# A change to a kernel

A Trainium2 kernel in raw Bass. Each change is traced through the code before it is run; then its result is given, and at the end why.

## The inputs

From the reference program:

~~~python
kernel_name = 'mk_adj_ffn_d4_adj_r2_1bdf22'
~~~

The reference program's inputs, by name, type and shape:

~~~text
x: float32 [16, 512, 128]
adj: int32 [16, 512, 512]
nodemask: float32 [16, 512]
L0_gnn_W: float32 [128, 128]
L0_gnn_a: float32 [256, 1]
L0_ffn_W_in: float32 [128, 644]
L0_ffn_conv_w: float32 [384, 4]
L0_ffn_conv_b: float32 [384]
L0_ffn_dt_bias: float32 [4]
L0_ffn_A_log: float32 [4]
L0_ffn_D: float32 [4]
L0_ffn_norm_w: float32 [256]
L0_ffn_W_out: float32 [256, 128]
L0_ffn_W_lin: float32 [128, 128]
L0_ffn_b_lin: float32 [128]
L1_gnn_W: float32 [128, 128]
L1_gnn_a: float32 [256, 1]
L1_ffn_router_w: float32 [8, 128]
L1_ffn_w1: float32 [8, 128, 128]
L1_ffn_b1: float32 [8, 128]
L1_ffn_w2: float32 [8, 128, 128]
L1_ffn_b2: float32 [8, 128]
L2_gnn_W: float32 [128, 128]
L2_gnn_a: float32 [256, 1]
L2_ffn_Wg: float32 [128, 8]
L2_ffn_bg: float32 [8]
L2_ffn_W1: float32 [8, 128, 512]
L2_ffn_b1: float32 [8, 512]
L2_ffn_W2: float32 [8, 512, 128]
L2_ffn_b2: float32 [8, 128]
L3_gnn_W: float32 [128, 128]
L3_gnn_b: float32 [128]
L3_gnn_a: float32 [4, 64]
L3_ffn_Wr: float32 [128, 8]
L3_ffn_br: float32 [8]
L3_ffn_ln_g: float32 [8, 128]
L3_ffn_ln_b: float32 [8, 128]
L3_ffn_W1: float32 [8, 128, 512]
L3_ffn_b1: float32 [8, 512]
L3_ffn_W2: float32 [8, 512, 128]
L3_ffn_b2: float32 [8, 128]
~~~

## The kernel

This version passes the check below. Parts that the changes do not touch are left out, as marked.

~~~python
import numpy as np
import concourse.bass as bass
from concourse import mybir
from contextlib import ExitStack
F32 = mybir.dt.float32
F32R = mybir.dt.float32r
BF16 = mybir.dt.bfloat16
I32 = mybir.dt.int32
U32 = mybir.dt.uint32
ALU = mybir.AluOpType
ACT = mybir.ActivationFunctionType
AX = mybir.AxisListType
B, N, D = 16, 512, 128
P = 128
R = N // P
PAIRS = B // 2
E = 8
LN_EPS = 1e-5
SLOPE = 0.2
MASKED = -float(2 ** 53)
def pairs(eng, body):
    body(0)
    with eng.Fori(1, PAIRS - 1) as pair:
        body(pair)
    body(PAIRS - 1)
def wait(eng, sem, value):
    if isinstance(value, int) and value <= 0:
        return
    eng.wait_ge(sem, value)
def layer_semaphores(nc, ctx, name):
# ... lines 31 to 34 left out
    def sem(n):
        made.append(nc.alloc_semaphore(name=f"{name}_{n}"))
        return made[-1]
    ctx.callback(clear)
    return sem
def alone(eng, passed):
    eng.sem_inc(passed, 1)
class Chain:
    def __init__(self, eng, sem, per_pair):
        self.eng, self.sem, self.per_pair = eng, sem, per_pair
        self.base, self.count, self.before = 0, 0, 0
    def pair(self, pair):
        self.base, self.count = pair * self.per_pair + self.before, 0
    def end_pair(self):
        assert self.count == self.per_pair, f"chain {self.count}"
    def link(self, ins):
        self.count += 1
        ins.then_inc(self.sem, 1)
# ... lines 53 to 61 stand in the diff
            return ctx.enter_context(nc.sbuf_tensor(f"{name}_{n}", shape, dt))
# ... lines 63 to 118 stand in the diff
            if load:
                x_in, adj, nm = load
                x_v = x_in.rearrange("b (r p) d -> p (b r) d", p=P)
                adj_v = adj.rearrange("b (r p) j -> p (b r) j", p=P)
# ... lines 123 to 129 stand in the diff
                    sp.dma_start(bias_row[:, r, :], bias.partition_broadcast(P)).then_inc(w_loaded, 16)
            if load:
                sp.dma_start(nm_sb[:, :], nm).then_inc(w_loaded, 16)
                def load_adj(pair, half):
# ... lines 134 to 147 stand in the diff
                        load_adj(pair, half)
                for half in range(2):
                    store_mask(PAIRS - 1, half)
# ... lines 151 to 198 stand in the diff
                act.wait_ge(xT_ready, 2 * pair + half + 1)
                nc.scalar.copy(xT[:, half, :], ps_xT[:, :]).then_inc(xT_copied, 1)
# ... lines 201 to 260 stand in the diff
                if load:
                    dve.wait_ge(x_loaded[0], 16)
                    if not (isinstance(pair, int) and pair == 0):
# ... lines 264 to 485 stand in the diff
    NG = E * HC
    LAG = 2
    LATE = LAG + 1
    unit = NG // 8
    S_TRANSPOSE, S_LOGITS, S_TOP, S_TANH, S_COMBINE_W, S_COMB_T, S_COMB_SPLIT = [unit * k for k in range(7)]
    S_OUT = LATE + 2
    S_UPDATE = S_OUT + 1
    S_STATS, S_NORM, S_NORM2 = unit + 1, 5 * unit, 7 * unit
    Hs = F32R if split_h else F32
    HR = 2 if split_h else 4
    ctx = ExitStack()
    with ctx:
        def sb(n, shape, dt=F32):
            return ctx.enter_context(nc.sbuf_tensor(f"{name}_{n}", shape, dt))
        def pb(n):
            return ctx.enter_context(nc.psum_tensor(f"{name}_{n}", [P, 512], F32))
        sem = layer_semaphores(nc, ctx, name)
# ... lines 503 to 511 left out
        with ExitStack() as setup:
            def ssb(n, shape, dt=F32):
                return setup.enter_context(nc.sbuf_tensor(f"{name}_{n}", shape, dt))
# ... lines 515 to 519 left out
            small_loaded, staged = sem("small_loaded"), [sem("staged0"), sem("staged1")]
            split_done, scaled, bias_mm, zeroed, w2_high = [sem(n) for n in ("w_split", "scaled", "bias_mm", "zeroed", "w2_high")]
            with nc.Block() as block:
# ... lines 523 to 528 left out
                def _(sp):
                    for dst, src in small:
                        sp.dma_start(dst, src).then_inc(small_loaded, 16)
                    for e in range(E):
                        wait(sp, split_done, 2 * e - 1)
                        sp.dma_start(stage[:, 0, :], w1[e]).then_inc(staged[0], 16)
                        wait(sp, split_done, 2 * e)
# ... lines 536 to 543 left out
                def _(dve):
# ... lines 545 to 548 left out
                    for e in range(E):
# ... lines 550 to 561 left out
                        if split_h:
                            nc.vector.tensor_copy(w2v, stage[:, 1, :]).then_inc(w2_high, 1)
                            dve.wait_ge(w2_high, e + 1)
                            nc.vector.tensor_tensor(w2l[:, e, :, :].rearrange("p c d -> p (c d)"), stage[:, 1, :],
                                                    w2v.bitcast(F32), ALU.subtract).then_inc(split_done, 1)
# ... lines 567 to 581 left out
        stats, aggr, rstd = sb("stats", [P, 2, R, 6]), sb("aggr", [P, 2, R, 2]), sb("rstd", [P, 2, R])
        xn = sb("xn", [P, 2, R, P])
        xT = sb("xT", [P, N])
# ... lines 585 to 604 left out
        ps_w, ps_xT, ps_small, ps_out = pb("ps_w"), pb("ps_xT"), pb("ps_small"), pb("ps_out")
        stats_ready, rstd_ready, xn_ready = sem("stats_ready"), sem("rstd_ready"), sem("xn_ready")
        stats2_ready, rstd2_ready, xn2_ready = sem("stats2_ready"), sem("rstd2_ready"), sem("xn2_ready")
        xT_ready, xT_copied = sem("xT_ready"), sem("xT_copied")
# ... lines 609 to 612 left out
        out_ready, x_done = sem("out_ready"), sem("x_done")
        dve_chain, pool_chain = sem("dve_chain"), sem("pool_chain")
        def steps(pair, half):
            first = isinstance(pair, int) and pair == 0 and half == 0
# ... lines 617 to 626 left out
            def rstd_of(pair, half):
                b = 2 * pair + half
                pool.wait_ge(stats_ready, b + 1)
                chain.link(nc.gpsimd.tensor_tensor(rstd[:, half, :], aggr[:, half, :, 1], env["eps"][:, :], ALU.add))
                nc.gpsimd.tensor_tensor(rstd[:, half, :], rstd[:, half, :], env["minus_half"][:, :], ALU.pow)\
                  .then_inc(rstd_ready, 1)
# ... lines 633 to 641 left out
                chain.link(nc.gpsimd.tensor_tensor(rstd2[:, :], aggr2[:, :, 1], env["eps"][:, :], ALU.add))
# ... lines 643 to 745 left out
            def normalize(pair, half):
                b = 2 * pair + half
                dve.wait_ge(rstd_ready, b + 1)
                wait(dve, xT_ready, b - 1)
                for r in range(R):
                    ins = nc.vector.tensor_scalar(xn[:, half, r, :], X[:, bass.ds(b * N + r * D, D)],
                                                  aggr[:, half, r, 0:1], rstd[:, half, r:r + 1], ALU.subtract, ALU.mult)
                ins.then_inc(xn_ready, 1)
# ... lines 754 to 979 left out
def mamba_layer(nc, env, name, w_in, conv_w, conv_b, dt_bias, a_log, d_skip, norm_w, w_out_t, w_lin, b_lin):
    X, ident = env["X"], env["ident"]
    INNER, STATE, HEADS, HEAD, TAPS = 256, 64, 4, 64, 4
# ... lines 983 to 985 left out
    PAD = 4
    RH = R * HEADS
    ctx = ExitStack()
    with ctx:
        def sb(n, shape, dt=F32):
            return ctx.enter_context(nc.sbuf_tensor(f"{name}_{n}", shape, dt))
        def pb(n):
            return ctx.enter_context(nc.psum_tensor(f"{name}_{n}", [P, 512], F32))
        sem = layer_semaphores(nc, ctx, name)
# ... lines 995 to 1010 left out
            zeros = ssb("zeros", [P, PAD])
# ... lines 1012 to 1066 left out
        stats, aggr, rstd = sb("stats", [P, 2, R, 6]), sb("aggr", [P, 2, R, 2]), sb("rstd", [P, 2, R])
        xn = sb("xn", [P, 2, R, P])
        xT = sb("xT", [P, N])
# ... lines 1070 to 1076 left out
        rest, exp_rest = sb("rest", [P, RH]), sb("exp_rest", [P, RH])
# ... lines 1078 to 1090 left out
        ps_bc, ps_c1, ps_c2, ps_s, ps_small, ps_c3 = [pb(n) for n in ("ps_bc", "ps_c1", "ps_c2", "ps_s", "ps_small", "ps_c3")]
# ... lines 1092 to 1102 left out
            def body(pair):
                for half in range(2):
                    first = isinstance(pair, int) and pair == 0 and half == 0
                    last = isinstance(pair, int) and pair == PAIRS - 1 and half == 1
                    nxt = (pair, 1) if half == 0 else (pair + 1, 0)
                    for r in range(R):
                        body_of(pair, half, r, first, last, nxt)
# ... lines 1110 to 1113 left out
            def rstd_of(pair, half):
                b = 2 * pair + half
                pool.wait_ge(stats_ready, b + 1)
                chain.link(nc.gpsimd.tensor_tensor(rstd[:, half, :], aggr[:, half, :, 1], env["eps"][:, :], ALU.add))
                nc.gpsimd.tensor_tensor(rstd[:, half, :], rstd[:, half, :], env["minus_half"][:, :], ALU.pow)\
                  .then_inc(rstd_ready, 1)
# ... lines 1120 to 1152 left out
            def body(pair):
                chain.pair(pair)
                inner(pair)
                if not (isinstance(pair, int) and pair == PAIRS - 1):
                    chain.end_pair()
# ... lines 1158 to 1160 left out
            def copy_xT(b):
                act.wait_ge(f_ready, b * FU + 1)
                wait(act, x_split, b)
                wait(act, f_ready, (b - 1) * FU + FU)
                nc.scalar.copy(xT[:, :], ps_f[0][:, :]).then_inc(f_read, 1)
# ... lines 1166 to 1401 left out
            def body(pair):
                chain.pair(pair)
                inner(pair)
                if not (isinstance(pair, int) and pair == PAIRS - 1):
                    chain.end_pair()
# ... lines 1407 to 1410 left out
        def _(pe):
# ... lines 1412 to 1506 left out
            def step(pair, half, r, first, last, nxt):
# ... lines 1508 to 1526 left out
def build(nc, a, out, layers=range(8), only_load=None):
    ctx = ExitStack()
    with ctx:
        X = ctx.enter_context(nc.sbuf_tensor("X", [P, B * N], F32))
        ident = ctx.enter_context(nc.sbuf_tensor("ident", [P, P], F32))
        minus_half = ctx.enter_context(nc.sbuf_tensor("minus_half", [P, R], F32))
        ident_zero, ident_done = (ctx.enter_context(nc.semaphore(n)) for n in ("ident_zero", "ident_done"))
        dve_passed, pool_passed = (ctx.enter_context(nc.semaphore(n)) for n in ("dve_passed", "pool_passed"))
        out_stored = ctx.enter_context(nc.semaphore("out_stored"))
        mask_dram = nc.dram_tensor("mask_dram", [B, P, R * N], BF16, kind="Internal").ap()
        eps = ctx.enter_context(nc.sbuf_tensor("eps", [P, R], F32))
        env = {"X": X, "ident": ident, "minus_half": minus_half, "eps": eps, "mask_dram": mask_dram,
               "dve_passed": dve_passed, "pool_passed": pool_passed}
        with nc.Block() as block:
            @block.gpsimd
            def _(pool):
                nc.gpsimd.memset(minus_half[:, :], -0.5)
                nc.gpsimd.memset(eps[:, :], LN_EPS)
                nc.gpsimd.memset(ident[:, :], 0.0).then_inc(ident_zero, 1)
# ... lines 1546 to 1551 left out
        else:
            gnn_layer(nc, env, "g0", a["L0_gnn_W"], a["L0_gnn_Wt"], a["L0_gnn_A"], 1, elu=True,
                      node_mask=True, load=(a["x"], a["adj"], a["nodemask"]))
# ... lines 1555 to 1574 left out
        with nc.Block() as block:
            @block.sync
            def _(sp):
                out_v = out.rearrange("b (r p) d -> p (b r) d", p=P)
                sp.dma_start(out_v, X[:, :].rearrange("p (t d) -> p t d", d=D)).then_inc(out_stored, 16)
                sp.wait_ge(out_stored, 16)
def _layout(inputs):
    arrays = {k: np.ascontiguousarray(v) for k, v in inputs.items()}
    arrays["nodemask"] = np.ascontiguousarray(inputs["nodemask"].reshape(B * R, P).T)
    for l in range(4):
        w, a = arrays.pop(f"L{l}_gnn_W"), arrays.pop(f"L{l}_gnn_a")
        if l >= 2:
            w = w.T
# ... lines 1588 to 1597 stand in the diff
    arrays["L0_ffn_conv_w"] = np.ascontiguousarray(arrays["L0_ffn_conv_w"].T)
    arrays["L0_ffn_W_out_t"] = np.ascontiguousarray(arrays.pop("L0_ffn_W_out").T)
    arrays["L1_ffn_router_w"] = np.ascontiguousarray(arrays["L1_ffn_router_w"].T)
    for l in (1, 2, 3):
        name = f"L{l}_ffn_b1"
        arrays[name] = np.ascontiguousarray(arrays[name].reshape(-1, P).T)
        arrays[f"L{l}_ffn_b2"] = np.ascontiguousarray(arrays[f"L{l}_ffn_b2"].T)
    for name in ("L3_ffn_ln_g", "L3_ffn_ln_b"):
        arrays[name] = np.ascontiguousarray(arrays[name].T)
# ... lines 1607 to 1618 left out
~~~

## The check

Each version is built for the chip and then run in the instruction-level simulator with its race detector on. The run must end, and the outputs must be finite and agree with the reference within bounds. A version can fail by a data race, a semaphore race, a deadlock, NaN or inf, wrong values, a read of memory that it has not written, or a refusal by the build. The simulator fills memory that was never written with NaN and refuses most reads of bytes that still belong to an earlier tile. The race detector takes semaphore waits and drains, with what follows from them, as order. Queue order serves between TensorE's matmuls and transposes, except in the row-tile case below; on another engine it does not order a compute instruction's write after an earlier compute instruction's read, whatever the distance. It also counts as data races, when nothing orders them, two engines on one PSUM bank and 32-partition quadrant, reads included; two matmuls from different row tiles of one tiling mode into one bank and quadrant; and two Pool instructions in which different Q7 cores both read or both write the same 16 partitions, the cores being counted from each operand's start partition. A wait on an engine's compute instruction covers its earlier compute instructions. Most reads of SBUF or PSUM bytes last written under another tensor's name are refused, padding included.

## Change 1, to the kernel above

~~~diff
--- before.py
+++ after.py
@@ -53,9 +53,15 @@
         self.eng.wait_ge(self.sem, self.base + self.count)
     def end_prologue(self):
         self.before, self.count = self.count, 0
-def gnn_layer(nc, env, name, w, wt, a_cols, heads, elu=False, node_mask=None, bias=None, load=None):
+def gnn_layer(nc, env, name, w, wt, a_pad, heads, elu=False, node_mask=None, bias=None, load=None):
     X, ident, mask_dram = env["X"], env["ident"], env["mask_dram"]
     C = D // heads
+    T = heads * R
+    Z_AT, LEAKY_AT, COPY_AT, ATTEND_AT = 5, 4, -1, -2
+    STATS_AT, NORM_AT, XT_AT, ROWS_AT, SPLIT_AT, SIDES_AT, WH_AT = 12, 11, 10, 9, 8, 7, 2
+    MASK_AT = 7
+    FINISH_AT, ELU_AT, UPDATE_AT = -(T + 2), -(T + 3), -(T + 4)
+    TAIL = T + 4
     ctx = ExitStack()
     with ctx:
         def sb(n, shape, dt=F32):
@@ -63,56 +69,70 @@
         def pb(n):
             return ctx.enter_context(nc.psum_tensor(f"{name}_{n}", [P, 512], F32))
         sem = layer_semaphores(nc, ctx, name)
-        w_sb, wt_sb, a_sb = sb("w", [P, D]), sb("wt", [P, D]), sb("a", [P, 2 * heads])
-        wa = sb("wa", [P, 2 * heads])
-        wt_bc = sb("wt_bc", [P, heads, P])
-        stats, aggr = sb("stats", [P, 2, R, 6]), sb("aggr", [P, 2, R, 2])
-        rstd = sb("rstd", [P, 2, R])
+        w_sb, wt_sb, a_sb = sb("w", [P, D]), sb("wt", [P, D]), sb("a", [P, P])
+        wa = sb("wa", [P, P])
+        st_const = sb("st_const", [P, 1])
+        row_lo, row_hi = sb("row_lo", [P, 1]), sb("row_hi", [P, 1])
+        head_lo, head_hi = sb("head_lo", [P, heads]), sb("head_hi", [P, heads])
+        stats, aggr, rstd = sb("stats", [P, 2, R, 6]), sb("aggr", [P, 2, R, 2]), sb("rstd", [P, 2, R])
         xn = sb("xn", [P, 2, R, P])
         xT = sb("xT", [P, 2, N])
         wh = sb("wh", [P, 2, R, D])
-        s_col = sb("s_col", [P, 2, R, heads])
-        tm = sb("tm", [P, 2, R, N])
-        tmax = sb("tmax", [P, 2, R])
-        z_max, top = sb("z_max", [P, R]), sb("top", [P, R])
-        c1, c2 = sb("c1", [P, 2, R]), sb("c2", [P, 2, R])
-        e1, e2 = sb("e1", [P, 2, N]), sb("e2", [P, 2, N])
-        prob = sb("prob", [P, 2, N])
-        probT = sb("probT", [P, 2, R, P])
-        rowsum = sb("rowsum", [P, 2, R, heads])
-        rinv = sb("rinv", [P, R, heads])
+        rows = sb("rows", [P, N], F32R)
+        lhs, rhs = sb("lhs", [P, 2, heads, N], F32R), sb("rhs", [P, 2, N], F32R)
+        score = sb("score", [P, 2, R, N])
+        z_max, z_low, neg_top = sb("z_max", [P, 2, R]), sb("z_low", [P, R]), sb("neg_top", [P, 2, R])
+        prob, probT = sb("prob", [P, R, N]), sb("probT", [P, R, R, P])
+        rowsum, rinv = sb("rowsum", [P, 2, R, heads]), sb("rinv", [P, R, heads])
         att = sb("att", [P, 2, N])
         neg, eneg = sb("neg", [P, N]), sb("eneg", [P, N])
+        mask = sb("mask", [P, 2, R * N], BF16)
         if bias is not None:
-            bias_col = sb("bias_col", [P, 1])
-            bias_lhs = sb("bias_lhs", [P, P])
-            bias_row = sb("bias_row", [P, R, D])
-            st_const = sb("st_const", [P, 2 * heads])
-            s_const = sb("s_const", [P, heads])
-        mask = sb("mask", [P, 2, R * N], BF16)
+            bias_col, bias_row = sb("bias_col", [P, 1]), sb("bias_row", [P, R, D])
         if load:
-            adj_in = sb("adj_in", [P, 2, R, N], I32)
-            nm_sb = sb("nm", [P, B * R])
-        ps_xT, ps_wh, ps_s, ps_out = pb("ps_xT"), pb("ps_wh"), pb("ps_s"), pb("ps_out")
-        ps_t = [pb(f"ps_t{i}") for i in range(2)]
+            adj_in, nm_sb = sb("adj_in", [P, 2, R, N], I32), sb("nm", [P, B * R])
+        ps_xT, ps_wh = pb("ps_xT"), pb("ps_wh")
+        ps_out = [pb(f"ps_out{i}") for i in range(2)]
+        ps_z = [pb(f"ps_z{i}") for i in range(2)]
         ps_pT = [pb(f"ps_pT{i}") for i in range(2)]
-        w_loaded, wa_done, wa_copied, setup_done = sem("w_loaded"), sem("wa_done"), sem("wa_copied"), sem("setup_done")
+        w_loaded, wa_done, wa_copied, consts = [sem(n) for n in ("w_loaded", "wa_done", "wa_copied", "consts")]
         stats_ready, rstd_ready, xn_ready = sem("stats_ready"), sem("rstd_ready"), sem("xn_ready")
-        xT_ready, xT_copied = sem("xT_ready"), sem("xT_copied")
-        wh_ready, wh_copied = sem("wh_ready"), sem("wh_copied")
-        t_ready, bias_ready, exps_ready = sem("t_ready"), sem("bias_ready"), sem("exps_ready")
-        prob_ready, pT_ready, pT_copied = sem("prob_ready"), sem("pT_ready"), sem("pT_copied")
-        out_done, out_used, neg_ready, eneg_ready = sem("out_done"), sem("out_used"), sem("neg_ready"), sem("eneg_ready")
-        att_ready, x_done = sem("att_ready"), sem("x_done")
+        xT_ready, xT_copied, wh_ready, wh_copied = [sem(n) for n in ("xT_ready", "xT_copied", "wh_ready", "wh_copied")]
+        rows_ready, rows_split, sides_ready = sem("rows_ready"), sem("rows_split"), sem("sides_ready")
+        z_ready, scored, leaky_done, top_ready = sem("z_ready"), sem("scored"), sem("leaky_done"), sem("top_ready")
+        prob_ready, pT_ready, pT_copied, out_done = [sem(n) for n in ("prob_ready", "pT_ready", "pT_copied", "out_done")]
+        out_used, neg_ready, eneg_ready, att_ready, x_done = [
+            sem(n) for n in ("out_used", "neg_ready", "eneg_ready", "att_ready", "x_done")]
         dve_chain, pool_chain = sem("dve_chain"), sem("pool_chain")
         if load:
-            x_loaded = [sem("x_loaded0"), sem("x_loaded1")]
-            adj_loaded = [sem("adj_loaded0"), sem("adj_loaded1")]
-            mask_done = sem("mask_done")
-            mask_stored = [sem("mask_stored0"), sem("mask_stored1")]
+            x_loaded, adj_loaded = [sem("x_loaded0"), sem("x_loaded1")], [sem("adj_loaded0"), sem("adj_loaded1")]
+            mask_done, mask_stored = sem("mask_done"), [sem("mask_stored0"), sem("mask_stored1")]
         else:
             mask_loaded = [sem("mask_loaded0"), sem("mask_loaded1")]
-            half_free = sem("half_free")
+        def tile_at(pair, half, k, ahead):
+            turn, rest = divmod(half * T + k + ahead, 2 * T)
+            if isinstance(pair, int) and not 0 <= pair + turn < PAIRS:
+                return None
+            return pair + turn, rest // T, rest % T // R, rest % R
+        def graph_at(pair, half, k, ahead):
+            t = tile_at(pair, half, k, ahead)
+            return t[:2] if t and t[2:] == (0, 0) else None
+        def tile_number(pair, half, h, r):
+            return (2 * pair + half) * T + h * R + r
+        def walk(eng, step):
+            before = -(-STATS_AT // T)
+            for k in range(-before * T, 0):
+                step(0, 0, k)
+            for k in range(2 * T):
+                step(0, k // T, k % T)
+            with eng.Fori(1, PAIRS - 2) as pair:
+                for k in range(2 * T):
+                    step(pair, k // T, k % T)
+            for pair in (PAIRS - 2, PAIRS - 1):
+                for k in range(2 * T):
+                    step(pair, k // T, k % T)
+            for k in range(TAIL - T + 1):
+                step(PAIRS, 0, k)
         block = ctx.enter_context(nc.Block())
         @block.sync
         def _(sp):
@@ -123,7 +143,7 @@
                 sp.dma_start(X[:, 0:2 * N].rearrange("p (t d) -> p t d", d=D), x_v[:, 0:2 * R, :]).then_inc(x_loaded[0], 16)
             sp.dma_start(w_sb[:, :], w).then_inc(w_loaded, 16)
             sp.dma_start(wt_sb[:, :], wt).then_inc(w_loaded, 16)
-            sp.dma_start(a_sb[:, :], a_cols).then_inc(w_loaded, 16)
+            sp.dma_start(a_sb[:, :], a_pad).then_inc(w_loaded, 16)
             if bias is not None:
                 sp.dma_start(bias_col[:, :], bias.rearrange("(p o) -> p o", o=1)).then_inc(w_loaded, 16)
                 for r in range(R):
@@ -134,14 +154,14 @@
                     wait(sp, mask_done, 2 * pair + half - 1)
                     sp.dma_start(adj_in[:, half, :, :], adj_v[:, bass.ds((2 * pair + half) * R, R), :])\
                       .then_inc(adj_loaded[half], 16)
-                load_adj(0, 0)
-                load_adj(0, 1)
-                sp.dma_start(X[:, 2 * N:B * N].rearrange("p (t d) -> p t d", d=D), x_v[:, 2 * R:, :]).then_inc(x_loaded[1], 16)
                 def store_mask(pair, half):
                     b = 2 * pair + half
                     sp.wait_ge(mask_done, b + 1)
                     sp.dma_start(mask_dram[bass.ds(b, 1)].rearrange("b p n -> p (b n)"), mask[:, half, :])\
                       .then_inc(mask_stored[half], 16)
+                load_adj(0, 0)
+                load_adj(0, 1)
+                sp.dma_start(X[:, 2 * N:B * N].rearrange("p (t d) -> p t d", d=D), x_v[:, 2 * R:, :]).then_inc(x_loaded[1], 16)
                 with sp.Fori(1, PAIRS) as pair:
                     for half in range(2):
                         store_mask(pair - 1, half)
@@ -151,48 +171,62 @@
                 for half in range(2):
                     sp.wait_ge(mask_stored[half], 16 * PAIRS)
             else:
-                with sp.Fori(0, PAIRS) as pair:
-                    for half in range(2):
-                        b = 2 * pair + half
-                        sp.wait_ge(half_free, b + 1)
-                        sp.dma_start(mask[:, half, :], mask_dram[bass.ds(b, 1)].rearrange("b p n -> p (b n)"))\
-                          .then_inc(mask_loaded[half], 16)
+                def load_mask(pair, half):
+                    wait(sp, scored, (2 * pair + half - 1) * T)
+                    sp.dma_start(mask[:, half, :], mask_dram[bass.ds(2 * pair + half, 1)].rearrange("b p n -> p (b n)"))\
+                      .then_inc(mask_loaded[half], 16)
+                load_mask(0, 0)
+                load_mask(0, 1)
+                with sp.Fori(1, PAIRS) as pair:
+                    load_mask(pair, 0)
+                    load_mask(pair, 1)
         n_loads = 16 * (3 + (1 + R if bias is not None else 0) + (1 if load else 0))
         @block.gpsimd
         def _(pool):
             def rstd_of(pair, half):
                 b = 2 * pair + half
                 pool.wait_ge(stats_ready, b + 1)
-                chain.link(nc.gpsimd.tensor_tensor(rstd[:, half, :], aggr[:, half, :, 1], env["eps"][:, :], ALU.add))
+                nc.gpsimd.tensor_tensor(rstd[:, half, :], aggr[:, half, :, 1], env["eps"][:, :], ALU.add)\
+                  .then_inc(pool_chain, 1)
+                pool.wait_ge(pool_chain, b + 1)
                 nc.gpsimd.tensor_tensor(rstd[:, half, :], rstd[:, half, :], env["minus_half"][:, :], ALU.pow)\
                   .then_inc(rstd_ready, 1)
+            def sides(pair, half):
+                b = 2 * pair + half
+                pool.wait_ge(rows_split, 3 * b + 3)
+                alone(pool, env["pool_passed"])
+                wait(pool, z_ready, (b - 1) * T)
+                alone(pool, env["pool_passed"])
+                for h in range(heads):
+                    nc.gpsimd.tensor_scalar(lhs[:, half, h, :], rows[:, :].bitcast(F32), head_lo[:, h:h + 1], head_hi[:, h:h + 1],
+                                            ALU.mult, ALU.add)
+                nc.gpsimd.tensor_scalar(rhs[:, half, :], rows[:, :].bitcast(F32), row_hi[:, :], row_lo[:, :], ALU.mult, ALU.add)\
+                    .then_inc(sides_ready, 1)
             def residual(pair, half):
                 b = 2 * pair + half
-                pool.wait_ge(att_ready, b + 1)
-                if bias is not None:
-                    chain.link(nc.gpsimd.tensor_tensor(att[:, half, :], att[:, half, :],
-                                                       bias_row[:, :, :].rearrange("p r d -> p (r d)"), ALU.add))
+                pool.wait_ge(out_used if bias is None else att_ready, b + 1)
                 alone(pool, env["pool_passed"])
                 nc.gpsimd.tensor_tensor(X[:, bass.ts(b, N)], X[:, bass.ts(b, N)], att[:, half, :], ALU.add)\
-                  .then_inc(x_done, 1)
-            chain = Chain(pool, pool_chain, 0)
-            if bias is not None:
-                pool.wait_ge(w_loaded, n_loads)
-            rstd_of(0, 0)
-            rstd_of(0, 1)
-            chain.end_prologue()
-            chain.per_pair = 4 if bias is not None else 2
-            def body(pair):
-                last = isinstance(pair, int) and pair == PAIRS - 1
-                chain.pair(pair)
-                for half in range(2):
-                    if not last:
-                        rstd_of(pair + 1, half)
-                    if not elu:
-                        residual(pair, half)
-                if not last:
-                    chain.end_pair()
-            pairs(pool, body)
+                    .then_inc(x_done, 1)
+            nc.gpsimd.memset(row_lo[0:64, :], 1.0)
+            nc.gpsimd.memset(row_lo[64:P, :], 0.0)
+            nc.gpsimd.memset(row_hi[0:64, :], 0.0)
+            nc.gpsimd.memset(row_hi[64:P, :], 1.0)
+            nc.gpsimd.memset(head_hi[0:64, :], 0.0)
+            nc.gpsimd.memset(head_lo[64:P, :], 0.0).then_inc(consts, 1)
+            pool.wait_ge(consts, 1)
+            nc.gpsimd.tensor_tensor(head_lo[0:64, :], ident[0:64, 0:heads], ident[0:64, 32:32 + heads], ALU.add)
+            nc.gpsimd.tensor_tensor(head_hi[64:P, :], ident[64:P, 64:64 + heads], ident[64:P, 96:96 + heads], ALU.add)\
+                .then_inc(consts, 1)
+            pool.wait_ge(consts, 2)
+            def step(pair, half, k):
+                if g := graph_at(pair, half, k, STATS_AT):
+                    rstd_of(*g)
+                if g := graph_at(pair, half, k, SIDES_AT):
+                    sides(*g)
+                if not elu and (g := graph_at(pair, half, k, UPDATE_AT)):
+                    residual(*g)
+            walk(pool, step)
         @block.scalar
         def _(act):
             def copy_xT(pair, half):
@@ -201,60 +235,43 @@
             def copy_wh(pair, half):
                 b = 2 * pair + half
                 act.wait_ge(wh_ready, b + 1)
-                wait(act, bias_ready, heads * (b - 1))
-                nc.scalar.copy(wh[:, half, :, :].rearrange("p r d -> p (r d)"), ps_wh[:, :])
-                nc.scalar.copy(s_col[:, half, :, :].rearrange("p r h -> p (r h)"), ps_s[:, 0:R * heads])\
-                  .then_inc(wh_copied, 1)
-            def exps(unit, u2, r):
+                wait(act, out_done, (b - 1) * T)
+                nc.scalar.copy(wh[:, half, :, :].rearrange("p r d -> p (r d)"), ps_wh[:, :]).then_inc(wh_copied, 1)
+            def exp(pair, half, h, r):
+                n = tile_number(pair, half, h, r)
                 if r == 0:
-                    act.wait_ge(bias_ready, unit + 1)
-                wait(act, prob_ready, unit * R + r - 1)
-                nc.scalar.activation(e1[:, r % 2, :], tm[:, u2, r, :], ACT.Exp, bias=c1[:, u2, r:r + 1])
-                nc.scalar.activation(e2[:, r % 2, :], tm[:, u2, r, :], ACT.Exp, bias=c2[:, u2, r:r + 1], scale=SLOPE)\
-                  .then_inc(exps_ready, 1)
-            def copy_pT(unit, r):
-                n = unit * R + r
+                    act.wait_ge(top_ready, (2 * pair + half) * heads + h + 1)
+                wait(act, pT_ready, n - R + 1)
+                if h == 0 and r == 0:
+                    wait(act, out_used, 2 * pair + half - 1)
+                nc.scalar.activation(prob[:, r, :], score[:, (half * heads + h) % 2, r, :], ACT.Exp,
+                                     bias=neg_top[:, (half * heads + h) % 2, r:r + 1],
+                                     accum_out=rowsum[:, half, r, h:h + 1]).then_inc(prob_ready, 1)
+            def copy_pT(pair, half, h, r):
+                n = tile_number(pair, half, h, r)
                 act.wait_ge(pT_ready, n + 1)
-                wait(act, out_done, n - 1)
-                nc.scalar.copy(probT[:, r % 2, :, :].rearrange("p c i -> p (c i)"), ps_pT[r % 2][:, :])\
-                  .then_inc(pT_copied, 1)
-            def elu_exp(b):
-                act.wait_ge(neg_ready, b + 1)
+                wait(act, out_done, n - R + 1)
+                nc.scalar.copy(probT[:, r, :, :].rearrange("p c i -> p (c i)"), ps_pT[r % 2][:, :]).then_inc(pT_copied, 1)
+            def elu_exp(pair, half):
+                act.wait_ge(neg_ready, 2 * pair + half + 1)
                 nc.scalar.activation(eneg[:, :], neg[:, :], ACT.Exp).then_inc(eneg_ready, 1)
             act.wait_ge(wa_done, 1)
-            nc.scalar.copy(wa[:, :], ps_s[:, 0:2 * heads]).then_inc(wa_copied, 1)
-            copy_xT(0, 0)
-            copy_wh(0, 0)
-            def body(pair):
-                first = isinstance(pair, int) and pair == 0
-                last = isinstance(pair, int) and pair == PAIRS - 1
-                for half in range(2):
-                    b = 2 * pair + half
-                    following = (pair, 1) if half == 0 else (pair + 1, 0)
-                    for h in range(heads):
-                        unit = b * heads + h
-                        u2 = (half * heads + h) % 2
-                        ahead = h == heads - 1 and not (last and half == 1)
-                        if ahead:
-                            copy_xT(*following)
-                        exps(unit, u2, 0)
-                        exps(unit, u2, 1)
-                        if ahead:
-                            copy_wh(*following)
-                        if elu and h == 0 and not (first and half == 0):
-                            elu_exp(b - 1)
-                        copy_pT(unit, 0)
-                        exps(unit, u2, 2)
-                        copy_pT(unit, 1)
-                        exps(unit, u2, 3)
-                        copy_pT(unit, 2)
-                        copy_pT(unit, 3)
-            pairs(act, body)
-            if elu:
-                elu_exp(B - 1)
+            nc.scalar.copy(wa[:, :], ps_wh[:, 0:P]).then_inc(wa_copied, 1)
+            nc.scalar.copy(st_const[:, :], ps_wh[:, P:P + 1]).then_inc(wa_copied, 1)
+            def step(pair, half, k):
+                if g := graph_at(pair, half, k, XT_AT):
+                    copy_xT(*g)
+                if t := tile_at(pair, half, k, 0):
+                    exp(*t)
+                if g := graph_at(pair, half, k, WH_AT):
+                    copy_wh(*g)
+                if t := tile_at(pair, half, k, COPY_AT):
+                    copy_pT(*t)
+                if elu and (g := graph_at(pair, half, k, ELU_AT)):
+                    elu_exp(*g)
+            walk(act, step)
         @block.vector
         def _(dve):
-            chain = Chain(dve, dve_chain, 0)
             def graph_stats(pair, half):
                 b = 2 * pair + half
                 wait(dve, xn_ready, b - 1)
@@ -264,222 +281,184 @@
                         dve.wait_ge(x_loaded[1], 16)
                 for r in range(R):
                     ins = nc.vector.bn_stats(stats[:, half, r, :], X[:, bass.ds(b * N + r * D, D)])
-                chain.link(ins)
+                ins.then_inc(dve_chain, 1)
+                dve.wait_ge(dve_chain, b + 1)
                 alone(dve, env["dve_passed"])
                 for r in range(R):
                     ins = nc.vector.bn_aggr(aggr[:, half, r, :], stats[:, half, r, :])
                 ins.then_inc(stats_ready, 1)
+            def normalize(pair, half):
+                b = 2 * pair + half
+                dve.wait_ge(rstd_ready, b + 1)
+                wait(dve, xT_ready, b - 1)
+                for r in range(R):
+                    ins = nc.vector.tensor_scalar(xn[:, half, r, :], X[:, bass.ds(b * N + r * D, D)],
+                                                  aggr[:, half, r, 0:1], rstd[:, half, r:r + 1], ALU.subtract, ALU.mult)
+                ins.then_inc(xn_ready, 1)
             def make_mask(pair, half):
                 dve.wait_ge(adj_loaded[half], 16 * (pair + 1))
                 wait(dve, mask_stored[half], 16 * pair)
                 nc.vector.tensor_scalar(mask[:, half, :], adj_in[:, half, :, :].rearrange("p r j -> p (r j)"),
                                         0.0, MASKED, ALU.is_le, ALU.mult).then_inc(mask_done, 1)
-            def normalize(pair, half):
-                b = 2 * pair + half
-                dve.wait_ge(rstd_ready, b + 1)
-                wait(dve, xT_ready, b - 1)
-                for r in range(R):
-                    ins = nc.vector.tensor_scalar(xn[:, half, r, :], X[:, bass.ds(b * N + r * D, D)],
-                                                  aggr[:, half, r, 0:1], rstd[:, half, r:r + 1], ALU.subtract, ALU.mult)
-                ins.then_inc(xn_ready, 1)
+            def split_rows(pair, half):
+                b = 2 * pair + half
+                dve.wait_ge(rows_ready, b + 1)
+                wait(dve, sides_ready, b)
+                nc.vector.tensor_scalar(rows[:, :], ps_xT[:, :], st_const[:, :], None, ALU.add).then_inc(rows_split, 1)
+                dve.wait_ge(rows_split, 3 * b + 1)
+                for q in (32, 96):
+                    nc.vector.scalar_tensor_tensor(rows[q:q + 32, :], ps_xT[q:q + 32, :], st_const[q:q + 32, :],
+                                                   rows[q:q + 32, :].bitcast(F32), ALU.add, ALU.subtract)\
+                        .then_inc(rows_split, 1)
             def scores(pair, half, h, r):
-                b = 2 * pair + half
-                unit = b * heads + h
-                u2 = (half * heads + h) % 2
-                if r == 0:
-                    dve.wait_ge(t_ready, unit + 1)
+                n = tile_number(pair, half, h, r)
+                dve.wait_ge(z_ready, n + 1)
                 if h == 0 and r == 0:
                     if load:
-                        dve.wait_ge(mask_done, b + 1)
+                        dve.wait_ge(mask_done, 2 * pair + half + 1)
                     else:
                         dve.wait_ge(mask_loaded[half], 16 * (pair + 1))
-                if r == 0:
-                    alone(dve, env["dve_passed"])
-                ins = nc.vector.tensor_tensor_reduce(out=tm[:, u2, r, :], in0=ps_t[u2][:, :],
-                                                     in1=mask[:, half, r * N:(r + 1) * N],
-                                                     scale=1.0, scalar=-3.0e38, op0=ALU.add, op1=ALU.max,
-                                                     accum_out=tmax[:, u2, r:r + 1])
-                return ins
-            def shifts(pair, half, h, ins):
-                b = 2 * pair + half
+                wait(dve, prob_ready, n - 2 * R + 1)
+                alone(dve, env["dve_passed"])
                 u2 = (half * heads + h) % 2
-                chain.link(ins)
-                dve.wait_ge(wh_copied, b + 1)
-                s = s_col[:, half, :, h]
-                if bias is not None:
-                    chain.link(nc.vector.tensor_scalar(s, s, s_const[:, h:h + 1], None, ALU.add))
-                chain.link(nc.vector.tensor_tensor(z_max[:, :], tmax[:, u2, :], s, ALU.add))
-                chain.link(nc.vector.scalar_tensor_tensor(top[:, :], z_max[:, :], SLOPE, z_max[:, :], ALU.mult, ALU.max))
-                ins = nc.vector.tensor_tensor(c1[:, u2, :], s, top[:, :], ALU.subtract)
-                if not load and h == heads - 1:
-                    ins.then_inc(half_free, 1)
-                nc.vector.scalar_tensor_tensor(c2[:, u2, :], s, SLOPE, top[:, :], ALU.mult, ALU.subtract)\
-                  .then_inc(bias_ready, 1)
-            def probs(pair, half, h, r):
-                n = ((2 * pair + half) * heads + h) * R + r
-                dve.wait_ge(exps_ready, n + 1)
-                wait(dve, pT_ready, n - 1)
-                nc.vector.scalar_tensor_tensor(prob[:, r % 2, :], e1[:, r % 2, :], 1.0, e2[:, r % 2, :], ALU.mult, ALU.max,
-                                               accum_out=rowsum[:, half, r, h:h + 1]).then_inc(prob_ready, 1)
+                nc.vector.tensor_tensor_reduce(out=score[:, u2, r, :], in0=ps_z[r % 2][:, :],
+                                               in1=mask[:, half, r * N:(r + 1) * N],
+                                               scale=1.0, scalar=-3.0e38, op0=ALU.add, op1=ALU.max,
+                                               accum_out=z_max[:, u2, r:r + 1]).then_inc(scored, 1)
+            def leaky(pair, half, h, r):
+                n = tile_number(pair, half, h, r)
+                u2 = (half * heads + h) % 2
+                dve.wait_ge(scored, n + 1)
+                nc.vector.scalar_tensor_tensor(score[:, u2, r, :], score[:, u2, r, :], SLOPE, score[:, u2, r, :],
+                                               ALU.mult, ALU.max).then_inc(leaky_done, 1)
+            def top(pair, half, h):
+                u = (2 * pair + half) * heads + h
+                u2 = (half * heads + h) % 2
+                nc.vector.tensor_scalar(z_low[:, :], z_max[:, u2, :], -SLOPE, None, ALU.mult).then_inc(leaky_done, 1)
+                dve.wait_ge(leaky_done, (u + 1) * (R + 1))
+                nc.vector.scalar_tensor_tensor(neg_top[:, u2, :], z_max[:, u2, :], -1.0, z_low[:, :], ALU.mult, ALU.min)\
+                    .then_inc(top_ready, 1)
             def finish(pair, half):
                 b = 2 * pair + half
-                dve.wait_ge(prob_ready, (b + 1) * heads * R)
-                chain.link(nc.vector.reciprocal(rinv[:, :, :], rowsum[:, half, :, :]))
+                dve.wait_ge(prob_ready, (b + 1) * T)
+                nc.vector.reciprocal(rinv[:, :, :], rowsum[:, half, :, :]).then_inc(finish_chain, 1)
+                dve.wait_ge(finish_chain, links * b + 1)
                 if node_mask is not None:
-                    chain.link(nc.vector.tensor_tensor(rinv[:, :, 0], rinv[:, :, 0], nm_sb[:, bass.ds(b * R, R)], ALU.mult))
-                dve.wait_ge(out_done, (b + 1) * heads * R)
+                    nc.vector.tensor_tensor(rinv[:, :, 0], rinv[:, :, 0], nm_sb[:, bass.ds(b * R, R)], ALU.mult)\
+                        .then_inc(finish_chain, 1)
+                    dve.wait_ge(finish_chain, links * b + 2)
+                dve.wait_ge(out_done, (b + 1) * T)
                 if not elu:
                     wait(dve, x_done, b - 1)
-                ins = nc.vector.tensor_tensor(att[:, half, :].rearrange("p (r h c) -> p r h c", r=R, h=heads),
-                                              ps_out[:, :].rearrange("p (r h c) -> p r h c", r=R, h=heads),
-                                              rinv[:, :, :].unsqueeze(3).to_broadcast([P, R, heads, C]), ALU.mult)
+                nc.vector.tensor_tensor(att[:, half, :].rearrange("p (r h c) -> p r h c", r=R, h=heads),
+                                        ps_out[half][:, :].rearrange("p (r h c) -> p r h c", r=R, h=heads),
+                                        rinv[:, :, :].unsqueeze(3).to_broadcast([P, R, heads, C]), ALU.mult)\
+                    .then_inc(out_used, 1)
+                dve.wait_ge(out_used, b + 1)
                 if elu:
-                    ins.then_inc(out_used, 1)
-                    dve.wait_ge(out_used, b + 1)
                     wait(dve, eneg_ready, b)
                     nc.vector.tensor_scalar(neg[:, :], att[:, half, :], 0.0, None, ALU.min).then_inc(neg_ready, 1)
-                else:
-                    ins.then_inc(att_ready, 1)
-            def elu_finish(b, half):
+                elif bias is not None:
+                    nc.vector.tensor_tensor(att[:, half, :], att[:, half, :], bias_row[:, :, :].rearrange("p r d -> p (r d)"),
+                                            ALU.add).then_inc(att_ready, 1)
+            def elu_update(pair, half):
+                b = 2 * pair + half
                 dve.wait_ge(eneg_ready, b + 1)
-                chain.link(nc.vector.scalar_tensor_tensor(att[:, half, :], att[:, half, :], 0.0, eneg[:, :], ALU.max, ALU.add))
+                nc.vector.scalar_tensor_tensor(att[:, half, :], att[:, half, :], 0.0, eneg[:, :], ALU.max, ALU.add)\
+                    .then_inc(att_ready, 1)
+                dve.wait_ge(att_ready, b + 1)
                 nc.vector.scalar_tensor_tensor(X[:, bass.ts(b, N)], att[:, half, :], -1.0, X[:, bass.ts(b, N)],
                                                ALU.add, ALU.add).then_inc(x_done, 1)
-            if not load:
-                dve.sem_inc(half_free, 2)
-            graph_stats(0, 0)
-            graph_stats(0, 1)
-            normalize(0, 0)
-            if load:
-                make_mask(0, 0)
-            normalize(0, 1)
-            if load:
-                make_mask(0, 1)
+            finish_chain = sem("finish_chain")
+            links = 2 if node_mask is not None else 1
             dve.wait_ge(w_loaded, n_loads)
-            dve.wait_ge(wa_copied, 1)
-            if bias is not None:
-                nc.vector.tensor_copy(bias_lhs[:, :], bias_col[:, :].to_broadcast([P, P]))
-            nc.vector.tensor_copy(wt_bc[:, :, :], wa[:, heads:2 * heads].unsqueeze(2).to_broadcast([P, heads, P]))\
-              .then_inc(setup_done, 1)
-            if bias is not None:
-                dve.wait_ge(wa_done, 2)
-                nc.vector.tensor_copy(st_const[:, :], ps_s[:, 64:64 + 2 * heads]).then_inc(setup_done, 1)
-                dve.wait_ge(setup_done, 2)
-                chain.link(nc.vector.tensor_tensor(s_const[:, :], st_const[:, 0:heads], st_const[:, heads:], ALU.add))
-            for r in range(R):
-                ins = scores(0, 0, 0, r)
-            shifts(0, 0, 0, ins)
-            chain.end_prologue()
-            n_shift = 4 if bias is not None else 3
-            chain.per_pair = 2 + 2 * heads * n_shift + 2 * (2 if node_mask is not None else 1) + (2 if elu else 0)
-            def body(pair):
-                first = isinstance(pair, int) and pair == 0
-                last = isinstance(pair, int) and pair == PAIRS - 1
-                chain.pair(pair)
-                for half in range(2):
-                    b = 2 * pair + half
-                    for h in range(heads):
-                        if h < heads - 1:
-                            nxt = (pair, half, h + 1)
-                        else:
-                            nxt = (pair, 1, 0) if half == 0 else (pair + 1, 0, 0)
-                        ahead = not (last and half == 1 and h == heads - 1)
-                        probs(pair, half, h, 0)
-                        if h == 0 and not last:
-                            graph_stats(pair + 1, half)
-                        probs(pair, half, h, 1)
-                        if elu and h == 0 and not (first and half == 0):
-                            elu_finish(b - 1, 1 - half)
-                        if ahead:
-                            scores(*nxt, 0)
-                        probs(pair, half, h, 2)
-                        if ahead:
-                            scores(*nxt, 1)
-                        probs(pair, half, h, 3)
-                        if ahead:
-                            scores(*nxt, 2)
-                            shifts(*nxt, scores(*nxt, 3))
-                    finish(pair, half)
-                    if not last:
-                        normalize(pair + 1, half)
-                        if load:
-                            make_mask(pair + 1, half)
-                if not (first or last):
-                    chain.end_pair()
-                elif first:
-                    chain.before -= chain.per_pair - chain.count
-            pairs(dve, body)
-            if elu:
-                elu_finish(B - 1, 1)
-                dve.wait_ge(x_done, B)
-            else:
-                dve.wait_ge(x_done, B)
+            dve.wait_ge(wa_copied, 2)
+            def step(pair, half, k):
+                if g := graph_at(pair, half, k, STATS_AT):
+                    graph_stats(*g)
+                if t := tile_at(pair, half, k, Z_AT):
+                    scores(*t)
+                if g := graph_at(pair, half, k, NORM_AT):
+                    normalize(*g)
+                if load and (g := graph_at(pair, half, k, MASK_AT)):
+                    make_mask(*g)
+                if t := tile_at(pair, half, k, LEAKY_AT):
+                    leaky(*t)
+                    if t[3] == R - 1:
+                        top(*t[:3])
+                if g := graph_at(pair, half, k, SPLIT_AT):
+                    split_rows(*g)
+                if g := graph_at(pair, half, k, FINISH_AT):
+                    finish(*g)
+                if elu and (g := graph_at(pair, half, k, UPDATE_AT)):
+                    elu_update(*g)
+            walk(dve, step)
+            dve.wait_ge(x_done, B)
         @block.tensor
         def _(pe):
-            def front(pair, half):
+            def transpose_x(pair, half):
                 b = 2 * pair + half
                 pe.wait_ge(xn_ready, b + 1)
+                wait(pe, rows_split, 3 * b)
                 for r in range(R):
                     ins = nc.tensor.transpose(ps_xT[:, r * P:(r + 1) * P], xn[:, half, r, :], ident[:, :])
                 ins.then_inc(xT_ready, 1)
+            def rows_of(pair, half):
+                b = 2 * pair + half
                 pe.wait_ge(xT_copied, b + 1)
+                nc.tensor.matmul(ps_xT[:, :], wa[:, :], xT[:, half, :], start=True, stop=True).then_inc(rows_ready, 1)
+            def wh_of(pair, half):
+                b = 2 * pair + half
                 wait(pe, wh_copied, b)
                 for r in range(R):
-                    nc.tensor.matmul(ps_wh[:, r * P:(r + 1) * P], xT[:, half, r * P:(r + 1) * P], w_sb[:, :],
-                                     start=True, stop=True)
-                for r in range(R):
-                    ins = nc.tensor.matmul(ps_s[:, r * heads:(r + 1) * heads], xT[:, half, r * P:(r + 1) * P],
-                                           wa[:, 0:heads], start=True, stop=True)
+                    ins = nc.tensor.matmul(ps_wh[:, r * P:(r + 1) * P], xT[:, half, r * P:(r + 1) * P], w_sb[:, :],
+                                           start=True, stop=True)
                 ins.then_inc(wh_ready, 1)
-            def t_rows(pair, half, h):
-                unit = (2 * pair + half) * heads + h
-                wait(pe, bias_ready, unit - 1)
-                nc.tensor.matmul(ps_t[(half * heads + h) % 2][:, :], wt_bc[:, h, :], xT[:, half, :],
-                                 start=True, stop=True).then_inc(t_ready, 1)
-            def transpose_probs(unit, r):
-                n = unit * R + r
+            def z_of(pair, half, h, r):
+                n = tile_number(pair, half, h, r)
+                if h == 0 and r == 0:
+                    pe.wait_ge(sides_ready, 2 * pair + half + 1)
+                wait(pe, scored, n - 1)
+                nc.tensor.matmul(ps_z[r % 2][:, :], lhs[:, half, h, r * P:(r + 1) * P], rhs[:, half, :],
+                                 start=True, stop=True).then_inc(z_ready, 1)
+            def transpose_probs(pair, half, h, r):
+                n = tile_number(pair, half, h, r)
                 pe.wait_ge(prob_ready, n + 1)
                 wait(pe, pT_copied, n - 1)
                 for c in range(R):
-                    ins = nc.tensor.transpose(ps_pT[r % 2][:, c * P:(c + 1) * P], prob[:, r % 2, c * P:(c + 1) * P],
-                                              ident[:, :])
+                    ins = nc.tensor.transpose(ps_pT[r % 2][:, c * P:(c + 1) * P], prob[:, r, c * P:(c + 1) * P], ident[:, :])
                 ins.then_inc(pT_ready, 1)
             def attend(pair, half, h, r):
                 b = 2 * pair + half
-                n = (b * heads + h) * R + r
+                n = tile_number(pair, half, h, r)
                 if h == 0 and r == 0:
-                    wait(pe, out_used if elu else att_ready, b)
+                    wait(pe, out_used, b - 1)
+                    pe.wait_ge(wh_copied, b + 1)
                 pe.wait_ge(pT_copied, n + 1)
                 for c in range(R):
-                    ins = nc.tensor.matmul(ps_out[:, r * D + h * C:r * D + (h + 1) * C], probT[:, r % 2, c, :],
+                    ins = nc.tensor.matmul(ps_out[half][:, r * D + h * C:r * D + (h + 1) * C], probT[:, r, c, :],
                                            wh[:, half, c, h * C:(h + 1) * C], start=c == 0, stop=c == R - 1)
                 ins.then_inc(out_done, 1)
             pe.wait_ge(w_loaded, n_loads)
-            nc.tensor.matmul(ps_s[:, 0:2 * heads], wt_sb[:, :], a_sb[:, :], start=True, stop=True).then_inc(wa_done, 1)
-            pe.wait_ge(setup_done, 1)
-            if bias is not None:
-                nc.tensor.matmul(ps_s[:, 64:64 + 2 * heads], bias_lhs[:, :], a_sb[:, :], start=True, stop=True)\
-                  .then_inc(wa_done, 1)
-                pe.wait_ge(setup_done, 2)
-            front(0, 0)
-            t_rows(0, 0, 0)
-            def body(pair):
-                last = isinstance(pair, int) and pair == PAIRS - 1
-                for half in range(2):
-                    for h in range(heads):
-                        unit = (2 * pair + half) * heads + h
-                        if h < heads - 1:
-                            t_rows(pair, half, h + 1)
-                        elif not (last and half == 1):
-                            following = (pair, 1) if half == 0 else (pair + 1, 0)
-                            front(*following)
-                            t_rows(*following, 0)
-                        for r in range(R):
-                            transpose_probs(unit, r)
-                            if r >= 1:
-                                attend(pair, half, h, r - 1)
-                        attend(pair, half, h, R - 1)
-            pairs(pe, body)
+            nc.tensor.matmul(ps_wh[:, 0:P], wt_sb[:, :], a_sb[:, :], start=True, stop=True)
+            nc.tensor.matmul(ps_wh[:, P:P + 1], a_sb[:, :], bias_col[:, :] if bias is not None else a_sb[:, P - 1:P],
+                             start=True, stop=True).then_inc(wa_done, 1)
+            pe.wait_ge(wa_copied, 2)
+            pe.wait_ge(consts, 2)
+            def step(pair, half, k):
+                if t := tile_at(pair, half, k, Z_AT):
+                    z_of(*t)
+                if g := graph_at(pair, half, k, ROWS_AT):
+                    rows_of(*g)
+                if t := tile_at(pair, half, k, ATTEND_AT):
+                    attend(*t)
+                if g := graph_at(pair, half, k, WH_AT):
+                    wh_of(*g)
+                if g := graph_at(pair, half, k, XT_AT):
+                    transpose_x(*g)
+                if t := tile_at(pair, half, k, 0):
+                    transpose_probs(*t)
+            walk(pe, step)
 def moe_layer(nc, env, name, w1, b1, w2, b2, router, router_bias, hidden, keep_tokens=False, own_ln=None, split_h=True):
     X, ident = env["X"], env["ident"]
     HC = hidden // P
@@ -1588,10 +1567,10 @@
         arrays[f"L{l}_gnn_W"], arrays[f"L{l}_gnn_Wt"] = np.ascontiguousarray(w), np.ascontiguousarray(w.T)
         heads = a.shape[0] if l == 3 else 1
         a = a.reshape(heads, 2, D // heads)
-        cols = np.zeros((D, 2 * heads), a.dtype)
+        cols = np.zeros((D, P), a.dtype)
         for h in range(heads):
-            for side in range(2):
-                cols[h * (D // heads):(h + 1) * (D // heads), side * heads + h] = a[h, side]
+            for q in range(4):
+                cols[h * (D // heads):(h + 1) * (D // heads), 32 * q + h] = a[h, q // 2]
         arrays[f"L{l}_gnn_A"] = cols
     for name in ("L0_ffn_conv_b", "L0_ffn_norm_w"):
         arrays[name] = np.ascontiguousarray(arrays[name].reshape(-1, P).T)
~~~

### Trace

1. The hunks in order.
- Signature and constants: `T = heads * R` and the stage offsets `STATS_AT` to `UPDATE_AT`.
- Buffers: `a`/`wa` become [P,P] and `st_const` [P,1]; new `row_*`, `head_*`, `rows`, `lhs`, `rhs`, `score`, `neg_top`; larger `prob`, `probT`. Banks: `ps_xT`, `ps_wh`, two `ps_out`, two `ps_z`, two `ps_pT`.
- Semaphores renamed, `half_free` and `setup_done` gone; `tile_at`, `graph_at`, `walk` added.
- SP: `a_pad` load, moved `store_mask`, new `load_mask`.
- Pool: constants, `rstd_of`, `sides`, `residual`.
- ACT: `exp`, the copies, `elu_exp`.
- DVE: `split_rows`, `scores`, `leaky`, `top`, `finish`, `elu_update`.
- PE: `rows_of`, `z_of`, `attend`, `transpose_x`.
- `_layout`: columns `32*q + h`.

2. Does `walk` visit every tile once? Take T=4. Prologue k=-12..-1: `STATS_AT` at k=-12 gives position 0, graph (0,0); at k=-4, position 8, turn 1, pair 1. Finish at k=-12 gives turn -3, hence None. `Fori(1, PAIRS - 2)` runs 1..5; the largest position is 7+12=19, turn 2, pair 7. The tail k=0..4 with -(T+4) reaches -T at k=4, graph (7,1). Positive offsets there give pair 8 or higher, None. At pair=1 the smallest graph is b=0 (update) or b=1 (finish, `x_done` value 0), so no register wait goes negative. T=16 behaves alike.

3. Is the mathematics the same? `wa` column 32q+h is W·a[h, q//2], so `rows_of` yields s in quadrants 0 and 1, t in 2 and 3. `split_rows` leaves the rounded value in 0 and 2 and the remainder in 1 and 3. `head_lo` selects rows h and 32+h; `head_hi` puts ones at 64+h and 96+h; `rhs` has ones below 64 and t above. The product is s_hi+s_lo+t_hi+t_lo. `st_const` is a column dot bias, per row; without bias the operand is column 127, which is zero for fewer than 32 heads. `neg_top` = min(-z, -0.2z) = -max(z, 0.2z). A fully masked row gives equal scores and exp(0)=1, uniform.

4. PSUM setup. Two matmuls write disjoint columns of `ps_wh`; `wa_done` sits on the second. ACT copies both and PE waits `wa_copied` 2 before reusing the bank. The second start clears bits, not data, as the Trainium skill's PSUM page says. In `attend`, each column group closes at c=3 before the next start, so the same rule is harmless. Eight banks in all.

5. `ps_xT` carries the transpose, then the rows. `rows_of` waits `xT_copied` b+1; the next `transpose_x` waits `rows_split` 3b, that is all three increments of graph b-1. The in-place subtractions wait 3b+1. Pool waits 3b+3, and DVE's next `rows` write waits `sides_ready` b. PSUM and SBUF operands start at q in both subtractions.

6. Could `copy_xT(b)` overwrite `xT[half]` while `wh_of(b-2)` reads it? With T=4 both fall at step G-10. PE's step lists `wh_of` before `transpose_x`, and ACT waits the latter's `xT_ready` b+1, which covers the earlier PE instruction. Closed by that order.

7. Pool constants. Half-range operands starting at 64 are counted as cores 0-3 on partitions 64-127. Full-range work would use cores 4-7 there. `pool.wait_ge(consts, 2)` stands between them. The memsets are waited through `consts` 1 before the adds. The memsets write disjoint ranges, covering with the adds every byte of `row_*` and `head_*`.

8. `lhs`/`rhs` reuse: `sides(b)` waits `z_ready` (b-1)T, covering graph b-2. `z_of(n)` waits `scored` n-1, covering tile n-2 of the same `ps_z` bank. F32R outputs are produced as F32R by DVE and Pool, 128x128 against 128x512, one bank.

9. Same-engine DVE hazards. `scores(n)` overwrites `score` and `z_max` of unit u-2; it waits `prob_ready` n-2R+1, and that exp waited `top_ready` for u-2, so leaky and both reads in `top` are complete. Is `z_low` rewritten safely? `top(u-1)` is issued at step s0; at s0+2 `leaky` waits `scored` of tile s0+6, issued at s0+1 after it. `top(u)` comes at s0+4, so the read is covered. `leaky_done` gives R+1 increments per unit, matching (u+1)(R+1). `neg_top[u2]` is free because the r=3 score waited on all four old exps. `stats`/`aggr` reuse is covered by `xn_ready` b-1.

10. ACT. `prob[:, r]` waits `pT_ready` n-3; `probT[:, r]` waits `out_done` n-3; `rowsum[half]` waits `out_used` b-1, after b-2's reciprocal. `copy_wh(b)` waits `out_done` (b-1)T: tile G-5 is attended at step G-3, while the copy is at G-2. `accum_out` is taken as overwriting `rowsum`; the Trainium skill does not say how a call starts the accumulator.

11. Finish. `finish_chain` counts 2 or 1 per graph, matching `links`. `rinv` is rewritten only after the previous `out_used` wait. `neg` waits `eneg_ready` b; `eneg` is rewritten after `neg_ready` b+1, which follows update b-1 on DVE. Non-elu `att` waits `x_done` b-1. With bias, Pool waits `att_ready`; DVE has waited `w_loaded` for `bias_row`. Update writes X after waiting `att_ready`, covering its normalization read.

12. Masks. `load_mask` waits `scored` (b-1)T, so both the old read and the previous DMA are over. `make_mask(b)` at G-7 follows tile G-5's `scored` wait at G-9, past the last b-2 score; it also waits `mask_stored`. SP's first loads skip their waits, so `x_loaded[1]` arrives. `load_adj` still waits `mask_done` b-1.

13. Is there a cycle? For graph start G: stats -12, norm -11, transpose and copy -10, rows -9, split -8, sides -7, z and scores n-5, top G-1 for head 0, exp n, copy n+1, attend n+2, finish G+T+2. Every wait is on an earlier step, or on the same step with the producer needing only earlier ones: ACT `copy_xT` needs PE `transpose_x`, ahead of `transpose_probs(s)`, which needs the later `exp(s)`. Attend(s-2) needs ACT's step s-1. No cycle appears. Transpose_x(b) needs split(b-1) at G-12 for T=4, earlier.

14. Space: for the loading layer about 123 KiB including X, far below the limit; four heads add 12 KiB of `lhs` without the 16 KiB `adj_in`.

15. Forecast: pass. The riskiest new access is ACT's write of `xT[half]` beside `wh_of(b-2)`, closed by `wh_of` preceding `transpose_x` in PE's step and by the `xT_ready` wait. Residual doubt lies in F32R writes by Pool, ACT accumulation and unseen register limits in the unrolled loop.

Verdict before the run: it passes the check (chance of passing: 82 in 100).

### Result

The version passed the check.

## Why change 1 passed

A near version failed with a data race:

~~~text
RaceCondition: Single-core race (core 0)
WRITE(g0_xT) without proper synchronization with prior op READ(g0_xT) which is PE instruction #21, but this WRITE is only synchronized with PE instructions through #20.
Prior Instruction I-1324 :  PE Matmult out=[dt.float32@g0_ps_wh_set:[[512, 128], [1, 128]]] in=[dt.float32@g0_w_set:[[128, 128], [1, 128]], dt.float32@g0_xT_set:[[1024, 128], [1, 128]]] start_tensor_calc=True stop_tensor_calc=True tile_size=(128, 128) tile_position=(0, 0) 
Current Instruction I-273 : ACT TensorCopy wait:S[g0_xT_ready]>=3 out=[dt.float32@g0_xT_set:[[1024, 128], [1, 512]]] in=[dt.float32@g0_ps_xT_set:[[512, 128], [1, 512]]]  update:S[g0_xT_copied]++1
~~~

From that version to this one:

~~~diff
--- before.py
+++ after.py
@@ -205,5 +205,5 @@
             def residual(pair, half):
                 b = 2 * pair + half
-                pool.wait_ge(att_ready, b + 1)
+                pool.wait_ge(out_used if bias is None else att_ready, b + 1)
                 alone(pool, env["pool_passed"])
                 nc.gpsimd.tensor_tensor(X[:, bass.ts(b, N)], X[:, bass.ts(b, N)], att[:, half, :], ALU.add)\
@@ -453,8 +453,8 @@
                 if t := tile_at(pair, half, k, ATTEND_AT):
                     attend(*t)
+                if g := graph_at(pair, half, k, WH_AT):
+                    wh_of(*g)
                 if g := graph_at(pair, half, k, XT_AT):
                     transpose_x(*g)
-                if g := graph_at(pair, half, k, WH_AT):
-                    wh_of(*g)
                 if t := tile_at(pair, half, k, 0):
                     transpose_probs(*t)
~~~

The reuse that the near run reports is `xT[:, half, :]`. With one head, T = 4, so graphs b and b-2, which share a half, start 8 steps apart. `WH_AT = 2` and `XT_AT = 10` then put `wh_of(b-2)` and `transpose_x(b)` in the same PE step.

For b = 2 that step is k = -2: -2+2 = 0 selects graph 0, and -2+10 = 8 selects graph 2. ACT's `copy_xT` overwrites half 0 after only `act.wait_ge(xT_ready, 2 * pair + half + 1)`, which is 3.

In the passing code `wh_of(*g)` stands before `transpose_x(*g)`. The transpose's increment therefore covers the older matmuls that read `xT`. The check states the deciding rule: "A wait on an engine's compute instruction covers its earlier compute instructions." The Trainium skill's TensorE page agrees for the chip, since matmuls complete in program order.

The near version has the two swapped. Its other difference, the wait in `residual`, plays no part in this race: `g0` is built with `elu=True`, and `residual` is called only when `elu` is false. Its message fits exactly: I-273, the ACT copy waiting `S[g0_xT_ready]>=3`, is ordered with PE only through #20. The reader I-1324, writing `g0_ps_wh` from `g0_w` and `g0_xT`, is #21, the first instruction after that transpose.

No wait in the copy names `wh_ready`, so program order inside the PE step is the whole protection.

The trace in hindsight. The forecast was right. Step 6 decided it: it names the same pair of accesses, puts both at G-10, and closes them by the order inside PE's step, as the near run confirms.

One number is off. Step 14's "about 123 KiB" recounts to about 121 KiB for the loading layer with X; the margin is unaffected.

The four-head case in steps 2 and 14 follows from the input `L3_gnn_a: float32 [4, 64]` and from `heads = a.shape[0] if l == 3 else 1` in `_layout`, though the call of the last layer is not printed. Step 10 assumed that `accum_out` overwrites `rowsum`.

The pass settles, for the build and simulator, the open doubts about F32R writes by Pool, ACT accumulation and registers in the unrolled loop. It settles none of them for the chip.

To carry over. When a software pipeline places the last reader of a double-buffered tile and the producer that releases its overwrite in the same step of one compute engine, and the overwriting engine has no wait for the reader itself, check that the reader is issued before the instruction whose semaphore the overwriting engine waits on. Work it out for the smallest stage count, where the two steps coincide.
